# Softmax denominators in the attention phase: all key tiles summed by ones-matmuls on TensorE, with the GpSimd partial sums and their semaphores removed

A Trainium2 kernel in raw Bass, reviewed for correctness before it was run.

## The reference

~~~python
import numpy as np
import jax
import jax.numpy as jnp
def _softmax(x, axis=-1):
    return jax.nn.softmax(x, axis=axis)
def _gelu(x):
    return jax.nn.gelu(x, approximate=True)
def _silu(x):
    return jax.nn.silu(x)
def _sigmoid(x):
    return jax.nn.sigmoid(x)
def _layernorm(x, axis=-1, eps=1e-05):
    m = jnp.mean(x, axis=axis, keepdims=True)
    v = jnp.var(x, axis=axis, keepdims=True)
    return (x - m) / jnp.sqrt(v + eps)
def _scatter_add(tgt, idx, src, axis=0):
    return tgt.at[idx].add(src)
def _segment_sum(src, seg, n):
    return jax.ops.segment_sum(src, seg, n)
kernel_name = 'mk_cond_seq_d2_seqx_r2_2882f8'
def setup_inputs(seed: int=0):
    np.random.seed(seed)
    _w = jnp.asarray
    def _rec_inputs():
        import jax
        import jax.numpy as jnp
        _rk = jax.random.key(seed)
        x = 7.22e-05 + 1 * jax.random.normal(jax.random.fold_in(_rk, 1), (2, 2048, 512), jnp.float32)
        _lenS = 2048 - jax.random.randint(jax.random.fold_in(_rk, 7), (2,), 0, max(1, 2048 // 4) + 1, jnp.int32)
        _lenS2 = 2048 - jax.random.randint(jax.random.fold_in(_rk, 8), (2,), 0, max(1, 2048 // 4) + 1, jnp.int32)
        cond_1024 = 0.0061147 + 1.02565 * jax.random.normal(jax.random.fold_in(_rk, 11), (2, 512), jnp.float32)
        return (x, cond_1024)
    x, cond_1024 = _rec_inputs()
    def _L0_cond_setup():
        import jax, jax.numpy as jnp
        import numpy as np
        B, L, D, NH, MLP = (4, 1024, 512, 16, 2048)
        KD = D // NH
        EPS = 1e-05
        def layer_norm(x, scale=None):
            mu = jnp.mean(x, axis=-1, keepdims=True)
            var = jnp.var(x, axis=-1, keepdims=True)
            y = (x - mu) * jax.lax.rsqrt(var + EPS)
            return y * scale if scale is not None else y
        def rotary_pos_emb(x):
            dim, seq = (x.shape[-1], x.shape[-2])
            inv_freqs = 10000.0 ** (-jnp.arange(0, dim, 2, dtype=jnp.float32) / dim)
            grid = jnp.arange(seq, dtype=jnp.float32)[:, None] * inv_freqs[None, :]
            sin = jnp.repeat(jnp.sin(grid), 2, axis=-1)
            cos = jnp.repeat(jnp.cos(grid), 2, axis=-1)
            x1, x2 = (x[..., ::2], x[..., 1::2])
            xs = jnp.stack([-x2, x1], axis=-1).reshape(x.shape)
            return x * cos + xs * sin
        key = jax.random.key(seed)
        ks = jax.random.split(key, 11)
        def lin(k, fan_in, fan_out):
            return jax.random.normal(k, (fan_in, fan_out), jnp.float32) / np.sqrt(fan_in)
        return {'x': jax.random.normal(ks[0], (B, L, D), jnp.float32), 't_emb': jax.random.normal(ks[1], (B, 1, D), jnp.float32), 'w_scale': lin(ks[2], D, D), 'w_offset': lin(ks[3], D, D), 'wq': lin(ks[4], D, D), 'wk': lin(ks[5], D, D), 'wv': lin(ks[6], D, D), 'wo': lin(ks[7], D, D), 'mlp_ln_scale': jnp.ones((D,), jnp.float32), 'w1': lin(ks[8], D, MLP), 'w2': lin(ks[9], MLP, D)}
    _L0_cond_all = _L0_cond_setup()
    _L0_cond_in = {k: v for k, v in _L0_cond_all.items() if k in ('w_scale', 'w_offset', 'wq', 'wk', 'wv', 'wo', 'mlp_ln_scale', 'w1', 'w2')}
    del _L0_cond_all
    def _L1_cond_setup():
        import jax, jax.numpy as jnp
        import numpy as np
        B, S, D = (4, 2048, 512)
        H, K = (16, 64)
        DV = 512
        FINAL = H * K
        EPS_ATT = 1e-30
        EPS_LN = 1e-06
        key = jax.random.key(seed)
        ks = jax.random.split(key, 12)
        s = 0.02
        return {'inputs': jax.random.normal(ks[0], (B, S, D), jnp.float32), 'vector': jax.random.normal(ks[1], (B, DV), jnp.float32), 'attention_weights': jax.random.normal(ks[2], (D, H), jnp.float32) * s, 'temperature': jnp.ones((1, 1, H), jnp.float32), 'values': jax.random.normal(ks[3], (D, H, K), jnp.float32) * s, 'operator': jax.random.normal(ks[4], (FINAL, DV), jnp.float32) * s, 'ff1': jax.random.normal(ks[5], (DV + D, D), jnp.float32) * s, 'ff1_bias': jnp.zeros((1, 1, D), jnp.float32), 'ff2': jax.random.normal(ks[6], (D, D), jnp.float32) * s, 'ff2_bias': jnp.zeros((1, 1, D), jnp.float32), 'ln_gamma': jnp.ones((D,), jnp.float32), 'ln_beta': jnp.zeros((D,), jnp.float32)}
    _L1_cond_all = _L1_cond_setup()
    _L1_cond_in = {k: v for k, v in _L1_cond_all.items() if k in ('attention_weights', 'temperature', 'values', 'operator', 'ff1', 'ff1_bias', 'ff2', 'ff2_bias', 'ln_gamma', 'ln_beta')}
    del _L1_cond_all
    return {'x': x, 'cond_1024': cond_1024, 'L0_cond_w_scale': _L0_cond_in['w_scale'], 'L0_cond_w_offset': _L0_cond_in['w_offset'], 'L0_cond_wq': _L0_cond_in['wq'], 'L0_cond_wk': _L0_cond_in['wk'], 'L0_cond_wv': _L0_cond_in['wv'], 'L0_cond_wo': _L0_cond_in['wo'], 'L0_cond_mlp_ln_scale': _L0_cond_in['mlp_ln_scale'], 'L0_cond_w1': _L0_cond_in['w1'], 'L0_cond_w2': _L0_cond_in['w2'], 'L1_cond_attention_weights': _L1_cond_in['attention_weights'], 'L1_cond_temperature': _L1_cond_in['temperature'], 'L1_cond_values': _L1_cond_in['values'], 'L1_cond_operator': _L1_cond_in['operator'], 'L1_cond_ff1': _L1_cond_in['ff1'], 'L1_cond_ff1_bias': _L1_cond_in['ff1_bias'], 'L1_cond_ff2': _L1_cond_in['ff2'], 'L1_cond_ff2_bias': _L1_cond_in['ff2_bias'], 'L1_cond_ln_gamma': _L1_cond_in['ln_gamma'], 'L1_cond_ln_beta': _L1_cond_in['ln_beta']}
def reference(x, cond_1024, L0_cond_w_scale, L0_cond_w_offset, L0_cond_wq, L0_cond_wk, L0_cond_wv, L0_cond_wo, L0_cond_mlp_ln_scale, L0_cond_w1, L0_cond_w2, L1_cond_attention_weights, L1_cond_temperature, L1_cond_values, L1_cond_operator, L1_cond_ff1, L1_cond_ff1_bias, L1_cond_ff2, L1_cond_ff2_bias, L1_cond_ln_gamma, L1_cond_ln_beta):
    import jax
    import jax.numpy as jnp
    def _L0_cond_ref(x, t_emb, w_scale, w_offset, wq, wk, wv, wo, mlp_ln_scale, w1, w2):
        import jax, jax.numpy as jnp
        import numpy as np
        B, L, D, NH, MLP = (4, 1024, 512, 16, 2048)
        KD = D // NH
        EPS = 1e-05
        def layer_norm(x, scale=None):
            mu = jnp.mean(x, axis=-1, keepdims=True)
            var = jnp.var(x, axis=-1, keepdims=True)
            y = (x - mu) * jax.lax.rsqrt(var + EPS)
            return y * scale if scale is not None else y
        def rotary_pos_emb(x):
            dim, seq = (x.shape[-1], x.shape[-2])
            inv_freqs = 10000.0 ** (-jnp.arange(0, dim, 2, dtype=jnp.float32) / dim)
            grid = jnp.arange(seq, dtype=jnp.float32)[:, None] * inv_freqs[None, :]
            sin = jnp.repeat(jnp.sin(grid), 2, axis=-1)
            cos = jnp.repeat(jnp.cos(grid), 2, axis=-1)
            x1, x2 = (x[..., ::2], x[..., 1::2])
            xs = jnp.stack([-x2, x1], axis=-1).reshape(x.shape)
            return x * cos + xs * sin
        b, l, d = x.shape
        scale = t_emb @ w_scale
        offset = t_emb @ w_offset
        h = layer_norm(x) * scale + offset
        q = h @ wq / jnp.sqrt(jnp.asarray(d, h.dtype))
        q = q.reshape(b, l, NH, KD).transpose(0, 2, 1, 3)
        k = (h @ wk).reshape(b, l, NH, KD).transpose(0, 2, 1, 3)
        v = (h @ wv).reshape(b, l, NH, KD).transpose(0, 2, 1, 3)
        q = rotary_pos_emb(q)
        k = rotary_pos_emb(k)
        logits = jnp.einsum('bhik,bhjk->bhij', q, k)
        a = jax.nn.softmax(logits, axis=-1)
        y = jnp.einsum('bhij,bhjv->bhiv', a, v)
        y = y.transpose(0, 2, 1, 3).reshape(b, l, d)
        x = x + y @ wo
        h2 = layer_norm(x, mlp_ln_scale)
        h2 = jax.nn.gelu(h2 @ w1) @ w2
        return x + h2
    def _L1_cond_ref(inputs, vector, attention_weights, temperature, values, operator, ff1, ff1_bias, ff2, ff2_bias, ln_gamma, ln_beta):
        import jax, jax.numpy as jnp
        import numpy as np
        B, S, D = (4, 2048, 512)
        H, K = (16, 64)
        DV = 512
        FINAL = H * K
        EPS_ATT = 1e-30
        EPS_LN = 1e-06
        att = inputs @ attention_weights
        att = att - jnp.max(att, axis=1, keepdims=True)
        att = jnp.exp(att * temperature)
        v = jnp.einsum('bsi,ihk->bshk', inputs, values)
        cumv = jnp.cumsum(v, axis=1)
        counts = jnp.arange(1, S + 1, dtype=inputs.dtype)[None, :, None]
        denom = att * counts + EPS_ATT
        attn_out = att[..., None] * cumv / denom[..., None]
        attn_out = attn_out.reshape(attn_out.shape[0], S, FINAL)
        op = attn_out @ operator + vector[:, None, :]
        concat = jnp.concatenate([inputs, op], axis=-1)
        res = jax.nn.relu(concat @ ff1 + ff1_bias)
        res = res @ ff2 + ff2_bias + inputs
        mu = jnp.mean(res, axis=-1, keepdims=True)
        var = jnp.mean(jnp.square(res - mu), axis=-1, keepdims=True)
        xhat = (res - mu) * jax.lax.rsqrt(var + EPS_LN)
        return xhat * ln_gamma + ln_beta
    x = _L0_cond_ref(x, cond_1024[:, None, :], L0_cond_w_scale, L0_cond_w_offset, L0_cond_wq, L0_cond_wk, L0_cond_wv, L0_cond_wo, L0_cond_mlp_ln_scale, L0_cond_w1, L0_cond_w2)
    x = _L1_cond_ref(x, cond_1024, L1_cond_attention_weights, L1_cond_temperature, L1_cond_values, L1_cond_operator, L1_cond_ff1, L1_cond_ff1_bias, L1_cond_ff2, L1_cond_ff2_bias, L1_cond_ln_gamma, L1_cond_ln_beta)
    return x
_drawn_inputs = setup_inputs
def setup_inputs(seed=0):
    import zlib
    import numpy as np
    out = dict(_drawn_inputs(seed))
    spreads = {'L0_cond_mlp_ln_scale': (1.0, 0.2),
     'L1_cond_temperature': (1.0, 0.6),
     'L1_cond_ff1_bias': (0.0, 0.406),
     'L1_cond_ff2_bias': (0.0, 0.1),
     'L1_cond_ln_gamma': (1.0, 0.2),
     'L1_cond_ln_beta': (0.0, 0.1)}
    factors = {'L0_cond_w_scale': 2.72,
     'L0_cond_wq': 4.127,
     'L0_cond_wk': 4.14,
     'L1_cond_attention_weights': 64.0,
     'L1_cond_values': 4.354,
     'L1_cond_operator': 4.489}
    for name, (base, spread) in spreads.items():
        noise = np.random.default_rng([zlib.crc32(name.encode()), seed]).standard_normal(out[name].shape)
        drawn = base * np.exp(spread * noise) if base else spread * noise
        out[name] = jnp.asarray(drawn.astype(out[name].dtype))
    for name, factor in factors.items():
        out[name] = (out[name] * factor).astype(out[name].dtype)
    return out
~~~

## The kernel before

This version passed the check below.

Parts that the change does not touch are left out, as marked.

~~~python
from contextlib import ExitStack
import concourse.bass as bass
import numpy as np
from concourse import mybir
F32 = mybir.dt.float32
F32R = mybir.dt.float32r
ACT = mybir.ActivationFunctionType
ALU = mybir.AluOpType
AX = mybir.AxisListType
P = 128
B, L, D = 2, 2048, 512
DC = D // P
NH, KD = 16, 32
G = P // KD
NG = NH // G
MLP = 2048
MC = MLP // P
TB = 512
NB = L // TB
TT = TB // P
LT = L // P
H2, K2 = 16, 64
HK = H2 * K2
HC = HK // P
S3 = 3 * KD
EPS1 = 1e-5
EPS2 = 1e-6
EPS_ATT = 1e-30
PR = 3
POOL_SUMS = (0, 1, 2, 4, 5, 7, 8, 10, 11, 13, 14)
PE_SUMS = tuple(k for k in range(LT) if k not in POOL_SUMS)
POOL_ROUNDS = len(POOL_SUMS) - 1
STEPS = NB * LT
AHEAD = G * TT + 2
PIECE_AT = [i * 43 // LT + (product > 0) for i in range(LT) for product in range(3)]
K_LAG = 4
Q_LAG = 3
Q_TURNS = ([(t, False, 2 * TT + i) for i, t in enumerate((3, 6, 9, 12))]
           + [(t, False, 3 * TT + i) for i, t in enumerate((17, 20, 24, 27))]
           + [(t, True, i) for i, t in enumerate((33, 36, 40, 43))]
           + [(t, True, TT + i) for i, t in enumerate((48, 51, 54, 57))])
W_AT = 44
def clear(nc, sems):
    sems = list(sems)
    with nc.Block() as block:
# ... lines 46 to 57 left out
        @block.gpsimd
        def _(pool):
            for s in sems[3::4]:
                pool.sem_clear(s)
def phase(nc, ctx, names):
    return {n: ctx.enter_context(nc.semaphore(n)) for n in names.split()}
def setup(nc, c, a, ff1b, ps, first):
    with ExitStack() as ctx:
        def sb(name, shape, dt=F32):
            return ctx.enter_context(nc.sbuf_tensor(name, shape, dt))
# ... lines 68 to 74 left out
        with nc.Block() as block:
# ... lines 76 to 93 left out
            @block.gpsimd
            def _(pool):
                nc.gpsimd.memset(c["ident"][:], 0.0).then_inc(s["mem_set"], 1)
                nc.gpsimd.memset(c["ones"][:], 1.0).then_inc(s["mem_set"], 1)
                pool.wait_ge(s["mem_set"], 2)
                nc.gpsimd.affine_select(out=c["ident"][:], in_=c["ident"][:], compare_op=ALU.not_equal, fill=1.0,
                                        base=0, pattern=[[-1, P]], channel_multiplier=1).then_inc(s["ident_set"], 1)
                pool.wait_ge(s["ident_set"], 1)
            @block.tensor
            def _(pe):
# ... lines 104 to 113 left out
            def _(dve):
# ... lines 115 to 122 left out
                nc.vector.tensor_tensor(c["bias1"][:].rearrange("p (f b) -> p f b", b=B),
                                        ps[:, 2 * n:3 * n].rearrange("p (f b) -> p f b", b=B), b1b,
                                        ALU.add).then_inc(s["vec_out"], 1)
def norm_sequence(nc, c, a, b, s, t, ps):
    share = HC // B
# ... lines 128 to 130 left out
    with nc.Block() as block:
# ... lines 132 to 154 left out
        def _(dve):
# ... lines 156 to 161 left out
            for n in range(NB):
# ... lines 163 to 169 left out
                if n:
                    dve.wait_ge(s["root"], n)
                nc.vector.tensor_scalar(t["va"][:], t["mv"][:, :, 1], EPS1, None, ALU.add).then_inc(s["var"], 1)
                dve.wait_ge(s["root"], n + 1)
                nc.vector.reciprocal(t["rs"][:], t["sd"][:]).then_inc(s["rstd"], 1)
# ... lines 175 to 205 left out
        def _(pe):
# ... lines 207 to 226 left out
            for i in range(NB - 2, share):
                product(i)
def plan(halves, attend, prepare):
    steps, tile, turn = [], 0, {"k": 0, "q": 0}
    for b in halves:
# ... lines 232 to 270 left out
    order = [x[:2] for st in steps for x in st["turns"]]
    return steps, order
def attend_groups(nc, c, a, g, s, t, ps, halves=(0, 1), attend=True, prepare=(True, True)):
    steps, order = plan(halves, attend, prepare)
    weights = prepare[1] and 0 in halves
    mx = [ps[:, i, :] for i in range(2)]
    sT = [ps[:, 2 + i, :] for i in range(2)]
    o_ps = ps[:, 4, :]
    l_ps = ps[:, 5, :]
    pq = [ps[:, i, 0:3 * P] for i in ((6,) if attend else (6, 4))]
    near = len(pq)
    turn = ps[0:S3, 7, :]
    steps_with = {"rotate": [st for st in steps if st["rotate"]]}
    tiles = len(steps_with["rotate"])
    blocks = len(halves) * NB if attend else 0
    def added(w, h):
        n, k = w // LT, w % LT
        done = n * POOL_ROUNDS + max(1, sum(x <= k for x in POOL_SUMS) - 1)
        return (done - 1) * G + h + 1
    def summed(w):
        return sum(x % LT in PE_SUMS for x in range(w + 1))
    ends = [(at + AHEAD) // (G * TT) for at, st in enumerate(steps)
            if st["job"] and st["job"][1] % (G * TT) == G * TT - 1]
    def max_sem(m):
        return s[f"max_set{m % 2}"], 16 * G * sum(x % 2 == m % 2 for x in ends if x <= m)
    def q_kept_for(at, b, j):
        tile = j // (G * TT) * TT + j % TT
        own = [x[1] + 1 for st in steps[:at] for x in st["turns"] if x[0] == "q" and x[2:] == (b, tile)]
        return own[-1] if own else 0
    def rotated_for(at, src, i):
        own = [st["rotate"][0] for st in steps[:at] if st["rotate"] and (1 - st["b"], st["rotate"][1]) == (src, i)]
        return 2 * (own[-1] + 1) if own else 0
    clear(nc, s.values())
    with nc.Block() as block:
        @block.sync
        def _(sp):
            mx_uses, tile_at, y_at, ending = 0, 0, 0, None
            def store(i):
                sp.wait_ge(s["y_done"], i + 1)
                b, n = halves[i // NB], i % NB
                rows = a["yT"][bass.ds(g * P, P), :] if attend else None
                sp.dma_start(rows[:, b * L + n * TB:b * L + (n + 1) * TB], t["o"][:]).then_inc(s["y_stored"], 16)
            def load_tile():
# ... lines 314 to 325 left out
            for at, st in enumerate(steps):
                if st["rotate"]:
                    load_tile()
                if weights and st["b"] == 0 and st["w"] in [W_AT + 2 * f for f in range(DC)]:
                    f = (st["w"] - W_AT) // 2
                    if f >= 2:
                        sp.wait_ge(s["w_lo"], 2 * (f - 1))
                    sp.dma_start(t["wraw"][:, f % 2, :],
                                 a["wqkv"][bass.ds(g + 1, 1), :, f, :].rearrange("a p n -> (a p) n"))\
                        .then_inc(s[f"w_in{f % 2}"], 16)
                if ending is not None:
                    m, n = ending
                    sp.wait_ge(s["mx_free"], mx_uses + (3 if st["job"] else 1))
                    mx_uses += 1
                    for h in range(G):
# ... lines 341 to 355 left out
            if blocks:
                sp.wait_ge(s["y_stored"], 16 * blocks)
            for m in range(2):
                if any(x % 2 == m for x in ends):
                    sp.wait_ge(s[f"max_set{m}"], 16 * G * sum(x % 2 == m for x in ends))
        @block.tensor
        def _(pe):
            mx_uses, turns = 0, 0
            def score(st, at, h):
                u = at * G + h
                if u >= 2:
                    pe.wait_ge(s["exp"], u - 1)
                b, n, k = st["b"], st["n"], st["k"]
                nc.tensor.matmul(sT[u % 2], t["kS"][0:S3 + 1, b, h, k * P:(k + 1) * P],
                                 t["qS"][0:S3 + 1, h, n * TB:(n + 1) * TB], start=True, stop=True)\
                    .then_inc(s["score"], 1)
            def maxima(st, at, k):
                nonlocal mx_uses
                b, j = st["job"]
                if k == 0:
                    if j == 0:
                        pe.wait_ge(s["k_kept"], (at // STEPS + 1) * LT if attend else LT)
                    need = q_kept_for(at, b, j)
                    if need:
                        pe.wait_ge(s["q_kept"], need)
                if mx_uses >= 2:
                    pe.wait_ge(s["mx_free"], mx_uses - 1)
                n, h, q = j // (G * TT), j // TT % G, j % TT
                nc.tensor.matmul(mx[mx_uses % 2], t["qS"][0:S3, h, n * TB + q * P:n * TB + (q + 1) * P],
                                 t["kS"][0:S3, b, h, k * TB:(k + 1) * TB], start=True, stop=True)\
                    .then_inc(s["mx_full"], 1)
                mx_uses += 1
            def turn_maxima(m, done):
                nonlocal mx_uses
                pe.wait_ge(s["neg_max"], done)
                pe.wait_ge(s["mx_free"], mx_uses - 1)
                nc.tensor.transpose(mx[mx_uses % 2][0:G * TT, 0:P], t["nm"][:, m % 2, :], c["ident"][:])\
                    .then_inc(s["mx_full"], 1)
                mx_uses += 1
            def values(w):
                n, k = w // LT, w % LT
                pe.wait_ge(s["exp"], G * (w + 1))
                if k == 0 and n:
                    pe.wait_ge(s["o_kept"], n)
                for h in range(G):
                    rows = slice(h * KD, (h + 1) * KD)
                    mm = nc.tensor.matmul(o_ps[rows, :], t["v"][:, steps[w]["b"], k, rows],
                                          t["p"][:, w % PR, h, :], start=(k == 0), stop=(k == LT - 1))
                mm.then_inc(s["pv"], 1)
            def sums(w):
                n, k = w // LT, w % LT
                if k == PE_SUMS[0] and n:
                    pe.wait_ge(s["l_kept"], n)
                for h in range(G):
                    mm = nc.tensor.matmul(l_ps[h * KD:(h + 1) * KD, :], c["ones"][:, 0:KD], t["p"][:, w % PR, h, :],
                                          start=(k == PE_SUMS[0]), stop=False)
                mm.then_inc(s["psum"], 1)
            def last_sums(n):
                pe.wait_ge(s["acc_done"], G * POOL_ROUNDS * (n + 1))
                for h in range(G):
                    mm = nc.tensor.matmul(l_ps[h * KD:(h + 1) * KD, :], c["ones"][:, 0:KD], t["acc"][:, h, :],
                                          start=False, stop=True)
                mm.then_inc(s["sum_done"], 1)
            def turn_stacks(st):
                nonlocal turns
                for x, number, _, _ in st["turns"]:
                    pe.wait_ge(s[f"{x}_split"], number + 1)
                    if turns:
                        before = order[turns - 1]
                        pe.wait_ge(s[f"{before[0]}_kept"], before[1] + 1)
                    for h in range(G):
                        mm = nc.tensor.transpose(turn[:, h * P:(h + 1) * P],
                                                 t[f"{x}_stk"][:, number % 2, h * S3:(h + 1) * S3], c["ident"][:])
                    mm.then_inc(s["turned"], 1)
                    turns += 1
            def pieces(st):
                for number, _, product in st["pieces"]:
                    if product == 0:
# ... lines 434 to 437 left out
                        if number == LT and weights:
                            pe.wait_ge(s["w_lo"], 2 * DC)
                    if product == 2:
                        pe.wait_ge(s["h_lo"], number + 1)
                    x, w = ((0, "wh"), (0, "wl"), (1, "wh"))[product]
                    for f in range(DC):
                        mm = nc.tensor.matmul(pq[number % near], t["h"][:, number % 2, x, f, :], t[w][:, f, :],
                                              start=(product == 0 and f == 0), stop=(product == 2 and f == DC - 1))
                    if product == 2:
                        mm.then_inc(s["proj"], 1)
            ended, ending = 0, None
            for at, st in enumerate(steps):
                k = st["k"]
                if attend and k == 0 and at:
                    sem, value = max_sem(at // LT)
                    pe.wait_ge(sem, value)
                for i in range(G):
                    if attend:
                        score(st, at, i)
                    if st["job"]:
                        maxima(st, at, i)
                    if i == 1:
                        if ending is not None:
                            ended += 1
                            turn_maxima(ending, ended)
                            ending = None
                        if attend and at:
                            values(at - 1)
                        turn_stacks(st)
                if attend and at and (at - 1) % LT in PE_SUMS:
                    sums(at - 1)
                if attend and at >= LT and k == 1:
                    last_sums(at // LT - 1)
                if st["job"] and st["job"][1] % (G * TT) == G * TT - 1:
                    ending = (at + AHEAD) // (G * TT)
                pieces(st)
            if attend:
                values(len(steps) - 1)
                sums(len(steps) - 1)
                last_sums(blocks - 1)
        @block.vector
        def _(dve):
            mx_uses, ended, ending = 0, 0, None
            def maxima(st, half):
                nonlocal mx_uses
                r = st["job"][1] % (G * TT)
                if r == 0 and half == 0 and ended:
                    dve.wait_ge(s["neg_max"], ended)
                for k in range(2 * half, 2 * half + 2):
                    dve.wait_ge(s["mx_full"], mx_uses + 1)
                    nc.vector.tensor_reduce(t["pm"][:, r, k:k + 1], mx[mx_uses % 2], AX.X, ALU.max)\
                        .then_inc(s["mx_free"], 1)
                    mx_uses += 1
            def end_maxima(m):
                dve.wait_ge(s["mx_free"], mx_uses)
                nc.vector.tensor_reduce(t["nm"][:, m % 2, :], t["pm"][:], AX.X, ALU.max, negate=True)\
                    .then_inc(s["neg_max"], 1)
            def keep_maxima(m):
                nonlocal mx_uses
                dve.wait_ge(s["mx_full"], mx_uses + 1)
                if m - 2 in ends:
                    sem, value = max_sem(m - 2)
                    dve.wait_ge(sem, value)
                nc.vector.tensor_copy(t["mT"][:, m % 2, :], mx[mx_uses % 2][0:G * TT, 0:P]).then_inc(s["mx_free"], 1)
                mx_uses += 1
            def rotate(number, i, nxt):
# ... lines 504 to 537 left out
            for at, st in enumerate(steps):
                if st["rotate"]:
                    rotate(*st["rotate"], 1 - st["b"])
                for half in range(2):
                    if st["job"]:
                        maxima(st, half)
                    if half == 0 and ending is not None:
                        keep_maxima(ending)
                        ending = None
                    if half == 0 and st["h_lo"] is not None:
                        split_lo(st["h_lo"])
                if st["job"] and st["job"][1] % (G * TT) == G * TT - 1:
# ... lines 550 to 552 left out
                if weights and st["b"] == 0 and st["w"] in [W_AT + 2 * f + 2 for f in range(DC)]:
                    f = (st["w"] - W_AT) // 2 - 1
                    dve.wait_ge(s["w_hi"], 2 * (f + 1))
                    weights_lo(nc, t, f, s["w_lo"])
                if attend and at >= LT and 4 <= at % LT <= 4 + TT:
                    finish(at // LT - 1, at % LT - 4)
            for part in range(TT + 1 if attend else 0):
                finish(blocks - 1, part)
        @block.scalar
        def _(act):
            def exps(at, heads):
                for h in heads:
                    if at >= PR:
                        v = at - PR
                        if v % LT not in PE_SUMS:
                            act.wait_ge(s["acc_done"], added(v, h))
                        elif h == 0:
                            act.wait_ge(s["psum"], summed(v))
                        if h == 0:
                            act.wait_ge(s["pv"], v + 1)
                    act.wait_ge(s["score"], at * G + h + 1)
                    nc.scalar.activation(t["p"][:, at % PR, h, :], sT[(at * G + h) % 2], ACT.Exp)\
                        .then_inc(s["exp"], 1)
            def keep_values(n):
                act.wait_ge(s["pv"], LT * (n + 1))
                if n:
                    act.wait_ge(s["y_stored"], 16 * n)
                nc.scalar.activation(t["o"][:], o_ps, ACT.Copy).then_inc(s["o_kept"], 1)
            def keep_sums(n):
                act.wait_ge(s["sum_done"], n + 1)
                nc.scalar.activation(t["l"][:], l_ps, ACT.Copy).then_inc(s["l_kept"], 1)
            def stack_hi(x, number, r):
                if number >= 2:
                    act.wait_ge(s["turned"], order.index((x, number - 2)) + 1)
                places = slice(0, 3, 2) if x == "q" else slice(0, 2, 1)
                out = t[f"{x}_stk"][:, number % 2].rearrange("p (h m d) -> p h m d", h=G, m=3)[:, :, places, :]
                nc.scalar.activation(out.bitcast(F32R), r.unsqueeze(2).broadcast_to([P, G, 2, KD]), ACT.Copy)\
                    .then_inc(s[f"{x}_hi"], 1)
            def split_hi(number):
                act.wait_ge(s[f"h_in{number % 2}"], 16 * (number // 2 + 1))
                if number >= 2:
                    act.wait_ge(s["proj"], number - 1)
# ... lines 595 to 597 left out
            for at, st in enumerate(steps):
                if attend:
                    exps(at, (0, 1))
                if st["rotate"]:
# ... lines 602 to 605 left out
                for x, number, src, i in st["turns"]:
                    act.wait_ge(s["turned"], order.index((x, number)) + 1)
                    dst = t["qS"][0:S3, :, i * P:(i + 1) * P] if x == "q" else t["kS"][0:S3, src, :, i * P:(i + 1) * P]
                    nc.scalar.activation(dst, turn.rearrange("r (h p) -> r h p", h=G), ACT.Copy)\
                        .then_inc(s[f"{x}_kept"], 1)
                if attend:
                    exps(at, (2, 3))
                if st["h_hi"] is not None:
                    split_hi(st["h_hi"])
                if st["rotate"]:
# ... lines 616 to 619 left out
                    need = rotated_for(at, src, i)
                    if need:
                        act.wait_ge(s["rotated"], need)
                    stack_hi("q", number, t["rq"][:, src, i, :].rearrange("p (h d) -> p h d", h=G))
                if weights and st["b"] == 0 and st["w"] in [W_AT + 2 * f + 1 for f in range(DC)]:
                    f = (st["w"] - W_AT) // 2
                    act.wait_ge(s[f"w_in{f % 2}"], 16 * (f // 2 + 1))
                    if f == 0:
                        act.wait_ge(s["proj"], LT)
                    weights_hi(nc, t, f, s["w_hi"])
                if attend and at >= LT and at % LT == 0:
                    keep_values(at // LT - 1)
                if attend and at >= LT and at % LT == 2:
                    keep_sums(at // LT - 1)
            if attend:
                keep_values(blocks - 1)
                keep_sums(blocks - 1)
        @block.gpsimd
        def _(pool):
            def stack_lo(x, number, r):
                pool.wait_ge(s[f"{x}_hi"], number + 1)
                stk = t[f"{x}_stk"][:, number % 2].rearrange("p (h m d) -> p h m d", h=G, m=3)
                place = 1 if x == "q" else 2
                nc.gpsimd.tensor_tensor(stk[:, :, place, :].bitcast(F32R), r, stk[:, :, 0, :], ALU.subtract)\
                    .then_inc(s[f"{x}_split"], 1)
            if not attend:
                nc.gpsimd.memset(t["kS"][S3:S3 + 1].bitcast(F32), 1.0).then_inc(s["ones_set"], 1)
                pool.wait_ge(s["ones_set"], 1)
            late = []
            for at, st in enumerate(steps):
                if st["k_prep"] is not None:
                    number = st["k_prep"]
                    stack_lo("k", number, t["rk"][:, number % 2, :].rearrange("p (h d) -> p h d", h=G))
                for number, src, i in late:
                    stack_lo("q", number, t["rq"][:, src, i, :].rearrange("p (h d) -> p h d", h=G))
                late = st["q_prep"]
                if attend and st["k"] in POOL_SUMS and st["k"]:
                    for h in range(G):
                        pool.wait_ge(s["exp"], at * G + h + 1)
                        if st["k"] == 1:
                            if at > LT:
                                pool.wait_ge(s["sum_done"], at // LT)
                            x = t["p"][:, (at - 1) % PR, h, :]
                        else:
                            pool.wait_ge(s["acc_done"], added(at, h) - G)
                            x = t["acc"][:, h, :]
                        nc.gpsimd.tensor_tensor(t["acc"][:, h, :], x, t["p"][:, at % PR, h, :], ALU.add)\
                            .then_inc(s["acc_done"], 1)
def weights_hi(nc, t, f, done):
    for cols, scale in ((slice(0, P), float(D) ** -0.5), (slice(P, 3 * P), 1.0)):
        nc.scalar.activation(t["wh"][:, f, cols], t["wraw"][:, f % 2, cols], ACT.Copy, scale=scale).then_inc(done, 1)
def weights_lo(nc, t, f, done):
    for cols, scale in ((slice(0, P), float(D) ** -0.5), (slice(P, 3 * P), 1.0)):
        nc.vector.scalar_tensor_tensor(out=t["wl"][:, f, cols], in0=t["wraw"][:, f % 2, cols], scalar=scale,
                                       in1=t["wh"][:, f, cols].bitcast(F32), op0=ALU.mult, op1=ALU.subtract)\
            .then_inc(done, 1)
def norm_all(nc, c, a, first):
    with ExitStack() as ctx:
        def sb(name, shape, dt=F32):
            return ctx.enter_context(nc.sbuf_tensor(name, shape, dt))
# ... lines 680 to 684 left out
        ps = ctx.enter_context(nc.psum_tensor("ps_norm", [P, 8, 512], F32))
        setup(nc, c, a, t["ff1b"], ps[:, 0, :], first)
        s = phase(nc, ctx, "x_in0 x_in1 vec_set stats aggr var root rstd xn_done turned affine op_in wp_done wp_out wp_stored "
                           "h_stored0 h_stored1 h_stored2 h_stored3")
        with nc.Fori(0, B) as b:
            norm_sequence(nc, c, a, b, s, t, ps)
def attention(nc, c, a, first):
    with ExitStack() as ctx:
        def sb(name, shape, dt=F32):
            return ctx.enter_context(nc.sbuf_tensor(name, shape, dt))
        t = dict(
            kS=sb("k_stack", [S3 + 1, B, G, L], F32R), qS=sb("q_stack", [S3 + 1, G, L], F32R),
            v=sb("v_tok", [P, B, LT, P]), rq=sb("q_rotated", [P, B, LT, P]), h=sb("h_tile", [P, 2, 2, DC, P], F32R),
            hr=sb("h_raw", [P, 2, DC, P]),
            p=sb("probs", [P, PR, G, TB]), acc=sb("prob_sums", [P, G, TB]),
            k_stk=sb("k_stk", [P, 2, G * S3]), q_stk=sb("q_stk", [P, 2, G * S3]), ra=sb("rot_a", [P, 2 * P]),
            rb=sb("rot_b", [P, 2 * P]), rk=sb("k_rotated", [P, 2, P]), pm=sb("part_max", [P, G * TT, L // TB]),
            nm=sb("neg_max_sb", [P, 2, G * TT]), mT=sb("max_turned", [G * TT, 2, P], F32R), o=sb("o_sb", [P, TB]),
            l=sb("l_sb", [P, TB]), **first)
        ps = ctx.enter_context(nc.psum_tensor("ps_att", [P, 8, 512], F32))
        names = ("h_in0 h_in1 h_hi h_lo proj rot_cos rot_sin rotated v_kept k_hi q_hi k_split q_split turned k_kept q_kept "
                 "w_in0 w_in1 w_hi w_lo mx_full mx_free neg_max max_set0 max_set1 score exp pv psum acc_done sum_done "
                 "o_kept l_kept rl y_done y_stored ones_set")
        s = phase(nc, ctx, " ".join("at_" + n for n in names.split()))
        s = {n[3:]: v for n, v in s.items()}
        attend_groups(nc, c, a, 0, s, t, ps, halves=(1,), attend=False)
        with nc.Fori(0, NG - 1) as g:
            attend_groups(nc, c, a, g, s, t, ps)
        attend_groups(nc, c, a, NG - 1, s, t, ps, prepare=(True, False))
def split_weights(nc, ctx, name, jobs, width):
    s = phase(nc, ctx, " ".join(f"{name}_{n}" for n in ("sw_in0", "sw_in1", "sw_hi", "sw_lo")))
    s = {n[len(name) + 1:]: v for n, v in s.items()}
    raw = ctx.enter_context(nc.sbuf_tensor(f"{name}_raw", [P, 2, width], F32))
    clear(nc, s.values())
# ... lines 719 to 736 left out
def project_out(nc, c, a, w1h, w1l):
    with ExitStack() as ctx:
        def sb(name, shape, dt=F32):
            return ctx.enter_context(nc.sbuf_tensor(name, shape, dt))
# ... lines 741 to 749 left out
        ps = ctx.enter_context(nc.psum_tensor("ps_out", [P, 8, 512], F32))
# ... lines 751 to 757 left out
        with nc.Fori(0, B) as b:
# ... lines 759 to 763 left out
            with nc.Block() as block:
# ... lines 765 to 834 left out
                def _(dve):
# ... lines 836 to 844 left out
                    for n in range(NB):
# ... lines 846 to 861 left out
                        if n:
                            dve.wait_ge(s["root"], n)
                        nc.vector.tensor_scalar(va[:], mv[:, :, 1], EPS1, None, ALU.add).then_inc(s["var"], 1)
                        dve.wait_ge(s["root"], n + 1)
                        nc.vector.reciprocal(rs[:], sd[:]).then_inc(s["rstd"], 1)
# ... lines 867 to 905 left out
NM = NB
def mlp(nc, c, a, w1h, w1l):
    with ExitStack() as ctx:
        def sb(name, shape, dt=F32):
            return ctx.enter_context(nc.sbuf_tensor(name, shape, dt))
# ... lines 911 to 928 left out
        ps = ctx.enter_context(nc.psum_tensor("ps_mlp", [P, 8, 512], F32))
# ... lines 930 to 933 left out
        with nc.Fori(0, B * NB // NM) as it:
# ... lines 935 to 939 left out
            with nc.Block() as block:
# ... lines 941 to 1042 left out
                @block.gpsimd
                def _(pool):
                    for u in range(NM * MC):
                        pool.wait_ge(s["g_hi"], u + 1)
                        if u >= 2:
                            pool.wait_ge(s["gw"], u - 1)
                        nc.gpsimd.tensor_tensor(gl[:, u % 2, :], gf[:, u % 2, :], gh[:, u % 2, :].bitcast(F32),
                                                ALU.subtract).then_inc(s["g_lo"], 1)
# ... lines 1051 to 1111 left out
def average(nc, c, a):
    with ExitStack() as ctx:
        def sb(name, shape, dt=F32):
            return ctx.enter_context(nc.sbuf_tensor(name, shape, dt))
# ... lines 1116 to 1126 left out
        ps = ctx.enter_context(nc.psum_tensor("ps_avg", [P, 8, 512], F32))
# ... lines 1128 to 1144 left out
def average_setup(nc, ctx, a, w):
    def sb(name, shape):
        return ctx.enter_context(nc.sbuf_tensor(name, shape, F32))
    R = (B - 1) * 64 + H2
    RAW = 3
# ... lines 1150 to 1163 left out
    POOL_JOBS = (2, 3, 4, 5)
    def lows(engine, e, which, done):
        for i in which:
            src, hi, lo = jobs[i]
            e.wait_ge(s["w_hi"], i + 1)
            engine.tensor_tensor(lo, raw[:, i % RAW, 0:src.shape[1]], hi.bitcast(F32), ALU.subtract).then_inc(done, 1)
    def wait_lows(e, n):
        pooled = sum(i < n for i in POOL_JOBS)
        if n > pooled:
            e.wait_ge(s["w_lo"], n - pooled)
        if pooled:
            e.wait_ge(s["w_lo_pool"], pooled)
    clear(nc, s.values())
    with nc.Block() as block:
# ... lines 1178 to 1193 left out
        @block.gpsimd
        def _(pool):
            for x in (lg, cnt, tmp):
                nc.gpsimd.memset(x[:], 1.0).then_inc(s["filled"], 1)
            nc.gpsimd.memset(w["rst"][:].bitcast(F32), 0.0).then_inc(s["zeroed"], 1)
            lows(nc.gpsimd, pool, POOL_JOBS, s["w_lo_pool"])
        @block.scalar
        def _(act):
            for i, (src, hi, _) in enumerate(jobs):
                act.wait_ge(s[f"w_in{i % RAW}"], 16 * (i // RAW + 1))
                nc.scalar.activation(hi, raw[:, i % RAW, 0:src.shape[1]], ACT.Copy).then_inc(s["w_hi"], 1)
                if i == 0:
                    act.wait_ge(s["scale"], 1)
                    nc.scalar.activation(lg[:], lg[:], ACT.Exp, bias=nb[:], scale=tmp[:]).then_inc(s["exp"], 1)
        @block.vector
        def _(dve):
            dve.wait_ge(s["gate_in"], 16 * 2 * B)
            nc.vector.tensor_reduce(mx[:], lg[:], AX.X, ALU.max).then_inc(s["gmax"], 1)
            dve.wait_ge(s["gmax"], 1)
            nc.vector.tensor_scalar(nb[:], mx[:], tmp[:], -1.0, ALU.mult, ALU.mult).then_inc(s["scale"], 1)
            lows(nc.vector, dve, (0,), s["w_lo"])
            dve.wait_ge(s["cnt_in"], 16 * B)
            dve.wait_ge(s["exp"], 1)
            nc.vector.tensor_tensor(den[:], lg[:], cnt[:], ALU.mult).then_inc(s["cnt"], 1)
            dve.wait_ge(s["cnt"], 1)
            nc.vector.tensor_scalar(den[:], den[:], EPS_ATT, None, ALU.add).then_inc(s["gden"], 1)
            lows(nc.vector, dve, (1,), s["w_lo"])
            dve.wait_ge(s["gden"], 1)
# ... lines 1222 to 1235 left out
def average_sequence(nc, c, a, b, s, ps, w, t):
# ... lines 1237 to 1255 left out
    HALVES = (slice(0, 2), slice(2, TT))
# ... lines 1257 to 1264 left out
    with nc.Block() as block:
# ... lines 1266 to 1294 left out
        def _(pe):
# ... lines 1296 to 1320 left out
            def values(n, h):
# ... lines 1322 to 1334 left out
                nc.tensor.matmul(gate_ps, w["sel"][:, h * P:(h + 1) * P], w["rst"][:, n * TB:(n + 1) * TB],
                                 start=True, stop=True).then_inc(s["gate"], 1)
            def gated(n, h):
                v = n * HC + h
# ... lines 1339 to 1375 left out
        def _(act):
# ... lines 1377 to 1381 left out
            def relu(n):
                act.wait_ge(s["aw"], (n + 1) * (HC + 1))
                for m in range(DC):
# ... lines 1385 to 1394 left out
                    nc.scalar.activation(sh[:, m, :], af[:, u % 2, :], ACT.Copy).then_inc(s["r_hi"], 1)
            def sums(n):
                act.wait_ge(s["sel_set"], 1)
                for f in range(DC):
# ... lines 1399 to 1438 left out
        def _(dve):
# ... lines 1440 to 1452 left out
            def variance(n, js=slice(0, TT)):
# ... lines 1454 to 1456 left out
                dve.wait_ge(s["aggr"], TT * n + js.stop)
                nc.vector.tensor_scalar(t["va"][:, js], t["mv"][:, js, 1], EPS2, None, ALU.add).then_inc(s["var"], 1)
            def rstd(part, js=slice(0, TT)):
                dve.wait_ge(s["root"], part + 1)
# ... lines 1461 to 1520 left out
        @block.gpsimd
        def _(pool):
            def shifted(n, j):
                pool.wait_ge(s["ga"], n * TT + j + 1)
                nc.gpsimd.tensor_tensor(z[:, n % 2, j, :], z[:, n % 2, j, :], w["be"][:], ALU.add)\
                    .then_inc(s["o"], 1)
            for n in range(NB + 1):
                if n:
                    for m in range(DC):
                        u = (n - 1) * DC + m
                        pool.wait_ge(s["r_hi"], u + 1)
                        nc.gpsimd.tensor_tensor(sl[:, m, :], af[:, u % 2, :], sh[:, m, :].bitcast(F32),
                                                ALU.subtract).then_inc(s["r_lo"], 1)
                for f in range(DC if n < NB else 0):
                    u = n * DC + f
                    pool.wait_ge(s["c_hi"], u + 1)
                    nc.gpsimd.tensor_tensor(cl[:, f, :], cf[:, u % 2, :], ch[:, f, :].bitcast(F32), ALU.subtract)\
                        .then_inc(s["c_lo"], 1)
                for h in range(HC if n < NB else 0):
                    v = n * HC + h
                    pool.wait_ge(s["a_hi"], v + 1)
                    nc.gpsimd.tensor_tensor(al[:, v % 2, :], af[:, v % 2, :], ah[:, v % 2, :].bitcast(F32),
                                            ALU.subtract).then_inc(s["a_lo"], 1)
                    if n and h < TT:
                        shifted(n - 1, h)
                    if h >= HC - TT:
                        j = h - (HC - TT)
                        pool.wait_ge(s["z_lo"], TT * n + j + 1)
                        nc.gpsimd.tensor_tensor(z[:, n % 2, j, :], z[:, n % 2, j, :], w["b2"][:], ALU.add)\
                            .then_inc(s["zb"], 1)
                for j in range(TT if n == NB else 0):
                    shifted(n - 1, j)
def program(nc, a, stop=9):
    def scratch(name, shape):
        return nc.dram_tensor(name, shape, F32).ap()
    a = dict(a, yT=scratch("yT", (D, B * L)), hS=scratch("hS", (B * LT, P, DC, P)), wp=scratch("wp", (P, HC, D)), x1=scratch("x1", (B * L, D)),
             h2T=scratch("h2T", (DC, P, B * L)), z=scratch("z", (B * L, D)), zT=scratch("zT", (DC, P, B * L)), att=scratch("att", (H2, B * L)))
    with ExitStack() as ctx:
        def sb(name, shape, dt=F32):
            return ctx.enter_context(nc.sbuf_tensor(name, shape, dt))
        c = {"ident": sb("ident", [P, P]), "ones": sb("ones", [P, KD]), "scale": sb("scale_all", [P, DC * B]),
             "offset": sb("offset_all", [P, DC * B]), "bias1": sb("bias1_all", [P, DC * B])}
        with ExitStack() as inner:
            first = {n: inner.enter_context(nc.sbuf_tensor(name, shape, dt)) for n, name, shape, dt in (
# ... lines 1565 to 1568 left out
        if stop >= 2:
            with ExitStack() as inner:
                w1h = inner.enter_context(nc.sbuf_tensor("w1_hi", [P, DC, MLP], F32R))
                w1l = inner.enter_context(nc.sbuf_tensor("w1_lo", [P, DC, MLP], F32R))
# ... lines 1573 to 1618 left out
def kernel(**inputs):
# ... lines 1620 to 1623 left out
    for name, v in laid_out(inputs).items():
        arrays[f"in_{name}"] = v
        a[name] = nc.dram_tensor(f"in_{name}", v.shape, mybir.dt.from_np(v.dtype), kind="ExternalInput").ap()
    a["out"] = nc.dram_tensor("out", (B * L, D), F32, kind="ExternalOutput").ap()
# ... lines 1628 to 1631 left out
~~~

## The change

The attention phase needs the row sums of the exponentiated scores. Until now GpSimd added eleven of the sixteen key tiles of a block into `acc`, and TensorE summed the other five plus `acc` with a ones-matmul. This version lets TensorE sum every key tile right after the value matmuls of the same step, accumulating over the block in one PSUM bank. The `acc` buffer, `acc_done`, `sum_done` and their bookkeeping go away, and ScalarE copies values and sums out together at the block boundary.

~~~diff
--- before.py
+++ after.py
@@ -26,11 +26,8 @@
 EPS1 = 1e-5
 EPS2 = 1e-6
 EPS_ATT = 1e-30
 PR = 3
-POOL_SUMS = (0, 1, 2, 4, 5, 7, 8, 10, 11, 13, 14)
-PE_SUMS = tuple(k for k in range(LT) if k not in POOL_SUMS)
-POOL_ROUNDS = len(POOL_SUMS) - 1
 STEPS = NB * LT
 AHEAD = G * TT + 2
 PIECE_AT = [i * 43 // LT + (product > 0) for i in range(LT) for product in range(3)]
 K_LAG = 4
@@ -282,14 +279,8 @@
     turn = ps[0:S3, 7, :]
     steps_with = {"rotate": [st for st in steps if st["rotate"]]}
     tiles = len(steps_with["rotate"])
     blocks = len(halves) * NB if attend else 0
-    def added(w, h):
-        n, k = w // LT, w % LT
-        done = n * POOL_ROUNDS + max(1, sum(x <= k for x in POOL_SUMS) - 1)
-        return (done - 1) * G + h + 1
-    def summed(w):
-        return sum(x % LT in PE_SUMS for x in range(w + 1))
     ends = [(at + AHEAD) // (G * TT) for at, st in enumerate(steps)
             if st["job"] and st["job"][1] % (G * TT) == G * TT - 1]
     def max_sem(m):
         return s[f"max_set{m % 2}"], 16 * G * sum(x % 2 == m % 2 for x in ends if x <= m)
@@ -403,20 +394,14 @@
                                           t["p"][:, w % PR, h, :], start=(k == 0), stop=(k == LT - 1))
                 mm.then_inc(s["pv"], 1)
             def sums(w):
                 n, k = w // LT, w % LT
-                if k == PE_SUMS[0] and n:
+                if k == 0 and n:
                     pe.wait_ge(s["l_kept"], n)
                 for h in range(G):
                     mm = nc.tensor.matmul(l_ps[h * KD:(h + 1) * KD, :], c["ones"][:, 0:KD], t["p"][:, w % PR, h, :],
-                                          start=(k == PE_SUMS[0]), stop=False)
+                                          start=(k == 0), stop=(k == LT - 1))
                 mm.then_inc(s["psum"], 1)
-            def last_sums(n):
-                pe.wait_ge(s["acc_done"], G * POOL_ROUNDS * (n + 1))
-                for h in range(G):
-                    mm = nc.tensor.matmul(l_ps[h * KD:(h + 1) * KD, :], c["ones"][:, 0:KD], t["acc"][:, h, :],
-                                          start=False, stop=True)
-                mm.then_inc(s["sum_done"], 1)
             def turn_stacks(st):
                 nonlocal turns
                 for x, number, _, _ in st["turns"]:
                     pe.wait_ge(s[f"{x}_split"], number + 1)
@@ -462,20 +447,16 @@
                             turn_maxima(ending, ended)
                             ending = None
                         if attend and at:
                             values(at - 1)
+                            sums(at - 1)
                         turn_stacks(st)
-                if attend and at and (at - 1) % LT in PE_SUMS:
-                    sums(at - 1)
-                if attend and at >= LT and k == 1:
-                    last_sums(at // LT - 1)
                 if st["job"] and st["job"][1] % (G * TT) == G * TT - 1:
                     ending = (at + AHEAD) // (G * TT)
                 pieces(st)
             if attend:
                 values(len(steps) - 1)
                 sums(len(steps) - 1)
-                last_sums(blocks - 1)
         @block.vector
         def _(dve):
             mx_uses, ended, ending = 0, 0, None
             def maxima(st, half):
@@ -562,15 +543,10 @@
         def _(act):
             def exps(at, heads):
                 for h in heads:
                     if at >= PR:
-                        v = at - PR
-                        if v % LT not in PE_SUMS:
-                            act.wait_ge(s["acc_done"], added(v, h))
-                        elif h == 0:
-                            act.wait_ge(s["psum"], summed(v))
                         if h == 0:
-                            act.wait_ge(s["pv"], v + 1)
+                            act.wait_ge(s["psum"], at - PR + 1)
                     act.wait_ge(s["score"], at * G + h + 1)
                     nc.scalar.activation(t["p"][:, at % PR, h, :], sT[(at * G + h) % 2], ACT.Exp)\
                         .then_inc(s["exp"], 1)
             def keep_values(n):
@@ -578,9 +554,9 @@
                 if n:
                     act.wait_ge(s["y_stored"], 16 * n)
                 nc.scalar.activation(t["o"][:], o_ps, ACT.Copy).then_inc(s["o_kept"], 1)
             def keep_sums(n):
-                act.wait_ge(s["sum_done"], n + 1)
+                act.wait_ge(s["psum"], LT * (n + 1))
                 nc.scalar.activation(t["l"][:], l_ps, ACT.Copy).then_inc(s["l_kept"], 1)
             def stack_hi(x, number, r):
                 if number >= 2:
                     act.wait_ge(s["turned"], order.index((x, number - 2)) + 1)
@@ -628,9 +604,8 @@
                         act.wait_ge(s["proj"], LT)
                     weights_hi(nc, t, f, s["w_hi"])
                 if attend and at >= LT and at % LT == 0:
                     keep_values(at // LT - 1)
-                if attend and at >= LT and at % LT == 2:
                     keep_sums(at // LT - 1)
             if attend:
                 keep_values(blocks - 1)
                 keep_sums(blocks - 1)
@@ -652,20 +627,8 @@
                     stack_lo("k", number, t["rk"][:, number % 2, :].rearrange("p (h d) -> p h d", h=G))
                 for number, src, i in late:
                     stack_lo("q", number, t["rq"][:, src, i, :].rearrange("p (h d) -> p h d", h=G))
                 late = st["q_prep"]
-                if attend and st["k"] in POOL_SUMS and st["k"]:
-                    for h in range(G):
-                        pool.wait_ge(s["exp"], at * G + h + 1)
-                        if st["k"] == 1:
-                            if at > LT:
-                                pool.wait_ge(s["sum_done"], at // LT)
-                            x = t["p"][:, (at - 1) % PR, h, :]
-                        else:
-                            pool.wait_ge(s["acc_done"], added(at, h) - G)
-                            x = t["acc"][:, h, :]
-                        nc.gpsimd.tensor_tensor(t["acc"][:, h, :], x, t["p"][:, at % PR, h, :], ALU.add)\
-                            .then_inc(s["acc_done"], 1)
 def weights_hi(nc, t, f, done):
     for cols, scale in ((slice(0, P), float(D) ** -0.5), (slice(P, 3 * P), 1.0)):
         nc.scalar.activation(t["wh"][:, f, cols], t["wraw"][:, f % 2, cols], ACT.Copy, scale=scale).then_inc(done, 1)
 def weights_lo(nc, t, f, done):
@@ -695,16 +658,16 @@
         t = dict(
             kS=sb("k_stack", [S3 + 1, B, G, L], F32R), qS=sb("q_stack", [S3 + 1, G, L], F32R),
             v=sb("v_tok", [P, B, LT, P]), rq=sb("q_rotated", [P, B, LT, P]), h=sb("h_tile", [P, 2, 2, DC, P], F32R),
             hr=sb("h_raw", [P, 2, DC, P]),
-            p=sb("probs", [P, PR, G, TB]), acc=sb("prob_sums", [P, G, TB]),
+            p=sb("probs", [P, PR, G, TB]),
             k_stk=sb("k_stk", [P, 2, G * S3]), q_stk=sb("q_stk", [P, 2, G * S3]), ra=sb("rot_a", [P, 2 * P]),
             rb=sb("rot_b", [P, 2 * P]), rk=sb("k_rotated", [P, 2, P]), pm=sb("part_max", [P, G * TT, L // TB]),
             nm=sb("neg_max_sb", [P, 2, G * TT]), mT=sb("max_turned", [G * TT, 2, P], F32R), o=sb("o_sb", [P, TB]),
             l=sb("l_sb", [P, TB]), **first)
         ps = ctx.enter_context(nc.psum_tensor("ps_att", [P, 8, 512], F32))
         names = ("h_in0 h_in1 h_hi h_lo proj rot_cos rot_sin rotated v_kept k_hi q_hi k_split q_split turned k_kept q_kept "
-                 "w_in0 w_in1 w_hi w_lo mx_full mx_free neg_max max_set0 max_set1 score exp pv psum acc_done sum_done "
+                 "w_in0 w_in1 w_hi w_lo mx_full mx_free neg_max max_set0 max_set1 score exp pv psum "
                  "o_kept l_kept rl y_done y_stored ones_set")
         s = phase(nc, ctx, " ".join("at_" + n for n in names.split()))
         s = {n[3:]: v for n, v in s.items()}
         attend_groups(nc, c, a, 0, s, t, ps, halves=(1,), attend=False)
~~~

## The check

The check is the build for the chip, then a run in the instruction-level simulator with its race detector on. The run must end, and the outputs must be finite and agree with the reference within bounds. The ways it can end:

A. it passes
B. a data race: two accesses to the same memory (SBUF, PSUM or DRAM) that nothing orders, a PSUM bank conflict among them
C. a semaphore race: a wait that different increments can meet, or an increment or clear that is not ordered with a wait and can change what the wait sees
D. deadlock or hang: instructions wait on each other for ever, whether the build finds the cycle, the simulator stops, or the run times out
E. NaN or inf turns up in an output or on the way
F. wrong values: finite, but they differ from the reference by more than the check allows
G. a read of memory that was never written or still holds another tile's data, or an access out of bounds
H. the build refuses the kernel: no space, an operand or instruction that the hardware rules do not allow, or a check of the builder such as low-precision accumulation
I. the chip stops the program with an error

## The review, before the run

**Probability buffer `p` (three slots).** ScalarE writes slot `at % PR`; `values(at-PR)` and `sums(at-PR)` are the last readers of its old content. The guard left of the old slot waits is `act.wait_ge(s["psum"], at - PR + 1)`. `sums(w)` increments `psum` once, on its fourth matmul, so the count is `w+1` after step `w`. With `w = at-3` the wait is exact.

Dropping the `pv` wait is sound because `sums` follows `values` on the same engine. The Trainium skill's TensorE page says matmuls complete in program order. The passing version already relied on this: four matmuls read `p` and only the last increments `pv`. Heads 1 to 3 follow head 0 in ScalarE order.

**Read of `p` by `sums`.** `sums(at-1)` has no `exp` wait of its own. It directly follows `values(at-1)`, which waits `exp >= G * (w + 1)`. The tail call has the same order.

**Bank 5 (`l_ps`).** TensorE opens it at `k == 0`, after `pe.wait_ge(s["l_kept"], n)`, and closes it at `k == LT - 1`. ScalarE reads it in `keep_sums(n)` after `psum >= LT*(n+1)`, the count of `sums(16n+15)`. The next write needs `l_kept >= n+1`, so reads and writes never overlap. All sixteen tiles enter once. Each head starts its own 32-partition quadrant, and the Trainium skill's PSUM page limits the clear to bank and written quadrants. `o_ps` already uses this pattern.

**Counts.** A group has 8 blocks and 128 steps. `psum` and `pv` both end at 128. The last `keep_values` and `keep_sums` wait for 128, with the tail `values` and `sums` issued. `clear(nc, s.values())` resets at every group, and only TensorE increments `psum`.

**Deadlock at a block boundary, at = 16.**
- TensorE step 16 issues scores 0 and 1, `values(15)`, `sums(15)`, turns, then scores 2 and 3. `sums(15)` has `k == 15` and does not wait on `l_kept`.
- ScalarE finishes its exps, then `keep_values(0)` needs `pv` 16 and `keep_sums(0)` needs `psum` 16. Both come from TensorE step 16.
- TensorE step 17 waits `o_kept >= 1`, then `l_kept >= 1`. The new wait sits right behind an old one and is fed by the next ScalarE instruction.
- `exps(17)` needs `psum >= 15`, from TensorE step 15. No cycle.

**SBUF `l` and `o`.** `keep_sums` moved from step 2 to step 0 of the next block but still follows `keep_values` on ScalarE. That call waits `y_stored >= 16*n`, hence `y_done` and the VectorE work of the previous block. Overwriting `l` is therefore ordered as before. `finish` still starts at step 4.

**Orderings lost with Pool.** This deserves the least trust. Pool formerly waited on `exp`, and others waited on `acc_done`; now Pool runs ahead.
- Its reads of `rk`/`rq` and the high parts are gated by `pool.wait_ge(s[f"{x}_hi"], number + 1)`, which follows ScalarE's own waits.
- Stack reuse is gated by ScalarE's `turned` wait for `number - 2`; TensorE raises that only after `{x}_split` from Pool.
- `rq` is rewritten in the next half. By then the old reads have passed through `q_split`, `turned`, `q_kept`, a maxima matmul and `mx_full` to VectorE.
- `rk` reuse lies in omitted code. The `attend=False` call already recycles `rk` with no Pool sums, which points to a guard independent of `acc_done`.

**`v` reuse.** New projections signal `proj` from `pieces`, after that step's `values` in TensorE order. Unaffected.

**Build.** No visible use of `acc`, `acc_done`, `sum_done`, `added`, `summed` or `POOL_SUMS` remains. SBUF shrinks by 8 KiB per partition. The matmul shapes and dtypes already occurred in the old `sums`.

**Numerics.** The denominator is the same fp32 sum in another order, with ones as weights and fp32 PSUM accumulation. There is no new uninitialised read.

Chances: A 93, B 2.5, C 0.5, D 1.5, E 0.3, F 0.8, G 0.4, H 0.8, I 0.2.

Forecast: A.

## The result

The version passed the check. It also gave the right result on a Trainium2 chip.

## An earlier try

An earlier version of this change deadlocked:

~~~text
DeadlockException: Deadlock detected!
simulate(): machine quiescent with 38 timeline(s) still parked — deadlock:
  core 0 I-2085: parked on SemWait { wait: SyncWait { sync_type: semaphore, id: 133, ant_name: Some("at_h_lo"), wait_mode: sem_ge_imm, wait_value: Some(8), wait_reg: None }, receive_overhead_ns: 0 }
  core 0 I-2833: parked on DeviceAcquire { device: Engine { engine: PE, component: WAIT_STAGE }, role: OTHER, parts: DeviceParts { mask: 65535, mode: 0 } }
  core 0 I-2833: parked on SemWait { wait: SyncWait { sync_type: semaphore, id: 160, ant_name: Some("at_l_kept"), wait_mode: sem_ge_imm, wait_value: Some(1), wait_reg: None }, receive_overhead_ns: 29 }
  core 0 I-2834: parked on DeviceAcquire { device: Engine { engine: PE, component: WAIT_STAGE }, role: OTHER, parts: DeviceParts { mask: 65535, mode: 0 } }
  core 0 I-2835: parked on DeviceAcquire { device: Engine { engine: PE, component: WAIT_STAGE }, role: OTHER, parts: DeviceParts { mask: 65535, mode: 0 } }
  core 0 I-2836: parked on DeviceAcquire { device: Engine { engine: PE, component: WAIT_STAGE }, role: OTHER, parts: DeviceParts { mask: 65535, mode: 0 } }
[cut]
~~~

From that version to this one:

~~~diff
--- before.py
+++ after.py
@@ -599,19 +599,18 @@
                     stack_hi("q", number, t["rq"][:, src, i, :].rearrange("p (h d) -> p h d", h=G))
                 if weights and st["b"] == 0 and st["w"] in [W_AT + 2 * f + 1 for f in range(DC)]:
                     f = (st["w"] - W_AT) // 2
                     act.wait_ge(s[f"w_in{f % 2}"], 16 * (f // 2 + 1))
                     if f == 0:
                         act.wait_ge(s["proj"], LT)
                     weights_hi(nc, t, f, s["w_hi"])
                 if attend and at >= LT and at % LT == 0:
                     keep_values(at // LT - 1)
-                if attend and at >= LT and at % LT == 2:
                     keep_sums(at // LT - 1)
             if attend:
                 keep_values(blocks - 1)
                 keep_sums(blocks - 1)
         @block.gpsimd
         def _(pool):
             def stack_lo(x, number, r):
                 pool.wait_ge(s[f"{x}_hi"], number + 1)
                 stk = t[f"{x}_stk"][:, number % 2].rearrange("p (h m d) -> p h m d", h=G, m=3)
~~~

## Why

**The l_kept handshake at a block boundary decides the case.** The old code opened bank 5 at `PE_SUMS[0]`, which is 3. TensorE's first wait on `l_kept` was therefore in `sums(19)`, in its step 20. `keep_sums(0)` stood in ScalarE step 18, and there was room. The change opens the bank at `k == 0`, so the wait moves to `sums(16)`, in TensorE step 17.

The earlier try left `keep_sums` under `at % LT == 2`. Code order in that version:
- TensorE step 17: scores u = 68 and 69, `values(16)`, then `sums(16)` with `pe.wait_ge(s["l_kept"], n)` and n = 1, then scores u = 70 and 71.
- ScalarE: `exps(17, (2, 3))`, then step 18, at whose end `keep_sums(0)` raises `l_kept`.

TensorE waits for `keep_sums(0)`. ScalarE cannot reach it, because head 2 of step 17 waits `score >= 17*4+2+1 = 71`, and only 70 scores stand before `sums(16)`. The tool's line agrees: I-2833 is parked in the PE wait stage on `at_l_kept` with value 1. In `sums`, n = 1 and k = 0 mean w = 16.

The fix removes one line, so `keep_sums(at // LT - 1)` falls under `at % LT == 0`, behind `keep_values`. It now stands in ScalarE step 16 and needs `psum >= 16`. That comes from `sums(15)` in TensorE step 16, which has k = 15 and no `l_kept` wait. In the printed lines the holder no longer stands behind anything the waiter blocks. The calls repeat every 16 steps; at later boundaries the copy also stands behind the `y_stored` wait of `keep_values`, as `keep_values` already did before the change, and the run ended.

**Bank 5.** ScalarE reads after `act.wait_ge(s["psum"], LT * (n + 1))`, and TensorE reopens after `l_kept >= n+1`. While the copy is pending, `psum` cannot pass 16(n+1), since `sums(16(n+1))` is held. For the last block, a threshold one lower would let the copy run against the last tile's matmuls (not run).

**Slots of `p`.** `act.wait_ge(s["psum"], at - PR + 1)` replaces three waits. It covers the value matmuls only because `sums(at - 1)` stands behind `values(at - 1)`, and all four matmuls of `sums` because the increment is on the fourth. With the two calls swapped, the `psum` count would no longer speak for the value matmuls; what would then hold ScalarE is its `score` wait, whose matmul TensorE issues in step `at`, two steps behind `values(at-PR)` (not run). `sums` likewise has no `exp` wait of its own; in the tail call it lives on the one in `values`.

**Denominator.** All 16 tiles enter once, with `start=(k == 0)` and `stop=(k == LT - 1)`. Each head writes its own 32 partitions, as `o_ps` already does.

**`l` in SBUF.** The copy moved two steps earlier, yet it still follows `keep_values(n)`, which waits `y_stored >= 16*n`, and so `y_done`. That `finish` has read `l` before `y_done` lies in lines left out; the race detector raised nothing.

**Not settled.** The output is cut, so ScalarE's parked line is not visible and its half of the cycle is counted from the code. If step 17 has turns, which `plan` decides in lines left out, ScalarE stops already at their `turned` wait, which TensorE also feeds behind `sums(16)`. The parked wait on `at_h_lo` is not needed for the cycle, and its place is not shown. Which group hung is not shown either. No run isolates the loss of Pool's old waits; the evidence that other lines cover them is the chain of printed waits that the review traces and the clean pass, and for `rk`, whose reuse lies in lines left out, mainly the pass.

## On a chip

A simulator pass alone leaves open whether the hardware's accumulation bits behave as modelled: the Trainium skill's PSUM page says wrong group flags give wrong numbers without an error. Here the stated chip run also gave the right result, which closes that for this run. Speed is not shown.

## The review in hindsight

The forecast was right. The deciding step was "Deadlock at a block boundary, at = 16", which placed the new `l_kept` wait in TensorE step 17 and found its supply in ScalarE step 16: "fed by the next ScalarE instruction". The earlier try confirms that this was the place to count.

There is a real gap in that step. It closed with "`exps(17)` needs `psum >= 15`", the wait of head 0. What blocks ScalarE in the earlier try is the score wait of heads 2 and 3, whose scores TensorE issues behind `sums(16)`, or an earlier `turned` wait if step 17 has turns. The conclusion holds because `keep_sums(0)` comes before all of `exps(17)`, but the review did not say that this is what makes it hold.

The deadlock step counts with the new place of `keep_sums`, but the move "from step 2 to step 0" is named as a change only under `l` and `o`. The earlier try shows that without this move the version hangs. The place given the least trust, Pool running ahead, caused nothing in the runs shown; the narrow place was the boundary.

## What to carry to other kernels

When an accumulation group is made to open earlier in its block, the wait for its evacuated bank moves earlier too, so check whether the evacuation has to move ahead with it. Write both engines' instructions around the boundary in code order and check that nothing in front of the evacuation needs something issued behind the new wait. Here one evacuation left two steps late was enough to deadlock, and moving it was the whole repair. When several waits are merged into one, check that the remaining increment stands behind every reader it now speaks for.
